# A change to a kernel

A Trainium2 kernel in raw Bass. Each change is traced through the code before it is run; then its result is given, and at the end why.

## The inputs

From the reference program:

~~~python
kernel_name = 'mk_gps_d2_gnn_r32_f79c3d'
~~~

The reference program's inputs, by name, type and shape:

~~~text
x: float32 [625, 256]
src: int32 [20000]
dst: int32 [20000]
L0_gnn_W: float32 [4, 256, 64]
L0_gnn_a_src: float32 [4, 64]
L0_gnn_a_dst: float32 [4, 64]
L0_mix_kln_weight: float32 [8, 1, 32]
L0_mix_kln_bias: float32 [8, 1, 32]
L0_mix_vln_weight: float32 [8, 1, 32]
L0_mix_vln_bias: float32 [8, 1, 32]
L0_ffn_Wr: float32 [256, 8]
L0_ffn_br: float32 [8]
L0_ffn_W1: float32 [8, 256, 256]
L0_ffn_b1: float32 [8, 256]
L0_ffn_g1: float32 [8, 256]
L0_ffn_be1: float32 [8, 256]
L0_ffn_m1: float32 [8, 256]
L0_ffn_v1: float32 [8, 256]
L0_ffn_W2: float32 [8, 256, 256]
L0_ffn_b2: float32 [8, 256]
L0_ffn_g2: float32 [8, 256]
L0_ffn_be2: float32 [8, 256]
L0_ffn_m2: float32 [8, 256]
L0_ffn_v2: float32 [8, 256]
L0_ffn_Wo: float32 [8, 256, 256]
L0_ffn_bo: float32 [8, 256]
L1_gnn_W1: float32 [256, 512]
L1_gnn_b1: float32 [512]
L1_gnn_W2: float32 [512, 512]
L1_gnn_b2: float32 [512]
L1_gnn_W3: float32 [512, 512]
L1_gnn_b3: float32 [512]
L1_gnn_Wfc: float32 [512, 256]
L1_gnn_bfc: float32 [256]
L1_mix_Wq: float32 [256, 8, 256]
L1_mix_bq: float32 [8, 256]
L1_mix_Wk: float32 [256, 8, 256]
L1_mix_bk: float32 [8, 256]
L1_mix_Wv: float32 [256, 8, 256]
L1_mix_bv: float32 [8, 256]
L1_mix_Wo: float32 [8, 256, 256]
L1_mix_bo: float32 [256]
L1_mix_proj: float32 [256, 256]
L1_mix_W1: float32 [256, 256]
L1_mix_bias1: float32 [256]
L1_mix_W2: float32 [256, 256]
L1_mix_bias2: float32 [256]
L1_mix_g1: float32 [256]
L1_mix_beta1: float32 [256]
L1_mix_g2: float32 [256]
L1_mix_beta2: float32 [256]
L1_ffn_router_w1: float32 [256, 128]
L1_ffn_router_b1: float32 [128]
L1_ffn_router_w2: float32 [128, 6]
L1_ffn_router_b2: float32 [6]
L1_ffn_expert_w1: float32 [6, 256, 256]
L1_ffn_expert_b1: float32 [6, 256]
L1_ffn_expert_w2: float32 [6, 256, 256]
L1_ffn_expert_b2: float32 [6, 256]
L1_ffn_expert_w3: float32 [6, 256, 256]
L1_ffn_expert_b3: float32 [6, 256]
~~~

## The kernel

This version passes the check below. Parts that the changes do not touch are left out, as marked.

~~~python
from contextlib import ExitStack
import numpy as np
import concourse.bass as bass
from concourse import mybir
F32 = mybir.dt.float32
F16 = mybir.dt.float16
F32R = mybir.dt.float32r
BF16 = mybir.dt.bfloat16
I32 = mybir.dt.int32
U16 = mybir.dt.uint16
ALU = mybir.AluOpType
ACT = mybir.ActivationFunctionType
# ... lines 13 to 15 left out
T = N // R
D = 256
# ... lines 18 to 40 left out
EARLY = 3
# ... lines 42 to 45 left out
WQ, WK, WV, WO = range(4)
MH, MO = 8, 32
class Own:
    def __init__(self, eng, sem):
        self.eng, self.sem, self.count = eng, sem, 0
    def add(self, instruction):
        self.count += 1
        instruction.then_inc(self.sem, 1)
    def settle(self):
        self.eng.wait_ge(self.sem, self.count)
class Scope:
    def __init__(self, nc, ctx, part):
        self.nc, self.ctx, self.part = nc, ctx, part
    def sb(self, name, shape, dt=F32):
        return self.ctx.enter_context(self.nc.sbuf_tensor(f"{self.part}_{name}", shape, dt))
    def parts(self, name, shape):
        return self.sb(name + "_hi", shape, F32R), self.sb(name + "_lo", shape, F32R)
    def ps(self, name, shape):
# ... lines 64 to 69 stand in the diff
    return ap.rearrange("(a d) -> a d", a=1).to_broadcast([n, ap.shape[0]])
def halves(ap):
    return ap.rearrange("p (c n) -> p c n", c=2)
def rest(engine, parts, whole, at=()):
    hi, lo = parts
    at = at or slice(None)
    return engine.tensor_tensor(lo[at], whole[at], hi[at].bitcast(F32), ALU.subtract)
def first_weight_low(eng, ops, g, entry, whole, m):
    eng.wait_ge(entry.w_hi, m + 1)
    hi, lo = (x[:, m] for x in g.w_parts)
    ops.tensor_tensor(lo, whole[m][:], hi.bitcast(F32), ALU.subtract).then_inc(entry.w_lo, 1)
def product(pe, nc, outs, blocks, left, right, left_low=(), right_low=(), more=False):
# ... lines 82 to 104 left out
def standardize(nc, own, w, nth, src, dst, done):
    own.eng.wait_ge(w.rstd_ready, nth + 1)
# ... lines 107 to 113 left out
def tile_deviations(nc, own, w, eps, var_ready, done):
    for t in range(T):
        own.eng.wait_ge(var_ready, t + 1)
# ... lines 117 to 124 left out
def tile_standardize(nc, own, w, src, dst, t, rstd_ready, done):
    own.eng.wait_ge(rstd_ready, t + 1)
    nc.vector.tensor_scalar(dst[:, t, :], src[:, t, :], w.mv[:, t, 0:1], w.rstd[:, t:t + 1], ALU.subtract, ALU.mult).then_inc(done, 1)
def first_weights_high(act, nc, g, entry, whole):
    for m in range(3):
        nc.scalar.copy(g.w_parts[0][:, m], whole[m][:]).then_inc(entry.w_hi, 1)
def turn_early(pe, nc, g, entry):
    pe.wait_ge(entry.xn, EARLY)
    for k in range(KB):
        for t in range(EARLY):
            mm = nc.tensor.transpose(g.fm[k][:, 1, t * R:(t + 1) * R], g.xn[:, t, k * P:(k + 1) * P], g.ident[0:R, 0:R])
    mm.then_inc(entry.turned, 1)
def turn_late(pe, nc, g, entry, t):
    pe.wait_ge(entry.xn, t + 1)
    for k in range(KB):
        mm = nc.tensor.transpose(g.rt[t - EARLY][:, k * R:(k + 1) * R], g.xn[:, t, k * P:(k + 1) * P], g.ident[0:R, 0:R])
    mm.then_inc(entry.turned, 1)
def late_columns(g, x, t):
    return x[:, :, t * R:(t + 1) * R], g.rt[t - EARLY][:, 0:KB * R].rearrange("p (k n) -> p k n", k=KB)
def split_early_high(act, nc, g, entry):
    act.wait_ge(entry.turned, 1)
    for k in range(KB):
        ins = nc.scalar.copy(g.xT_parts[0][:, k, 0:EARLY * R], g.fm[k][:, 1, 0:EARLY * R])
    ins.then_inc(entry.high, 1)
def split_late_high(act, nc, g, entry, t):
    act.wait_ge(entry.turned, t - EARLY + 2)
    to, src = late_columns(g, g.xT_parts[0], t)
    nc.scalar.copy(to, src).then_inc(entry.high, 1)
def whole_early(act, nc, g, entry):
    act.wait_ge(entry.low, 1)
    for k in range(KB):
        ins = nc.scalar.copy(g.xT[:, k, 0:EARLY * R], g.fm[k][:, 1, 0:EARLY * R])
    ins.then_inc(entry.whole, 1)
def whole_late(act, nc, g, entry, t):
    act.wait_ge(entry.low, t - EARLY + 2)
    to, src = late_columns(g, g.xT, t)
    nc.scalar.copy(to, src).then_inc(entry.whole, 1)
def split_early_low(dve, nc, g, entry):
    dve.wait_ge(entry.high, 1)
    for k in range(KB):
        at = (slice(None), k, slice(0, EARLY * R))
        ins = nc.vector.tensor_tensor(g.xT_parts[1][at], g.fm[k][:, 1, 0:EARLY * R], g.xT_parts[0][at].bitcast(F32), ALU.subtract)
    ins.then_inc(entry.low, 1)
def split_late_low(dve, nc, g, entry, t):
    dve.wait_ge(entry.high, t - EARLY + 2)
    to, src = late_columns(g, g.xT_parts[1], t)
    nc.vector.tensor_tensor(to, src, late_columns(g, g.xT_parts[0], t)[0].bitcast(F32), ALU.subtract).then_inc(entry.low, 1)
def first_product(pe, nc, g, entry, half, f):
    at = slice(half * CH, (half + 1) * CH)
    tiles = 1 if half == 0 else T - EARLY + 1
    if half:
        pe.wait_ge(entry.low, 1)
        if entry.needs_whole:
            pe.wait_ge(entry.whole, 1)
    pe.wait_ge(entry.high, tiles)
    pe.wait_ge(entry.w_hi, 1)
    mm = product(pe, nc, [(g.fm[f][:, half, 0:CH], at)], KB, lambda i, k: g.w_parts[i][:, 0, k, f * P:(f + 1) * P], lambda j, k: g.xT_parts[j][:, k],
                 left_low=(entry.w_lo, 1), right_low=(entry.low, tiles))
# ... lines 183 to 187 left out
def deviation(nc, own, w, nth, eps):
    own.eng.wait_ge(w.var_ready, nth + 1)
# ... lines 190 to 192 left out
def count_mix_and_attend(nc, inp, g):
    with ExitStack() as ctx:
        a = Scope(nc, ctx, "count")
# ... lines 196 to 238 left out
        x_in, edges_in, gat_in, mix_in = (a.sem(n) for n in ("x_in", "edges_in", "gat_in", "mix_in"))
        consts, zeros = a.sem("consts"), a.sem("zeros")
        hot, src_hot, away_ready, split_edges, hot_used, counted, unloaded, decoded = (
            a.sem(n) for n in ("hot", "src_hot", "away_ready", "split_edges", "hot_used", "counted", "unloaded", "decoded"))
        vec = a.sem("vec")
        xn_ready, xt_mm, xt_ready, h_mm, h_ready = (a.sem(n) for n in ("xn_ready", "xt_mm", "xt_ready", "h_mm", "h_ready"))
        dev_ready, sq_ready, kv_in, kv_ready, kv_mm, kv_block, out_mm, base = (
            a.sem(n) for n in ("dev_ready", "sq_ready", "kv_in", "kv_ready", "kv_mm", "kv_block", "out_mm", "base"))
        pool = a.sem("pool")
        score_ready, score_mm, score_copied, score_out = (a.sem(n) for n in ("score_ready", "score_mm", "score_copied", "score_out"))
        rows_in = [a.sem(f"rows_in{h}") for h in range(GH)]
        leaked, scaled, edges_ready, mask_ready, edges_mm, edges_turned, maxed, weighted, turned, tails_mm, tails, used, agg_mm, agg_made = (
            a.sem(n) for n in ("leaked", "scaled", "edges_ready", "mask_ready", "edges_mm", "edges_turned", "maxed", "weighted",
                               "turned", "tails_mm", "tails", "used", "agg_mm", "agg_made"))
        par_in, par_mm, out_counted = a.sem("par_in"), a.sem("par_mm"), a.sem("out_counted")
        tile_var, tile_rstd = a.sem("tile_var"), a.sem("tile_rstd")
        entry = g.entries[0]
# ... lines 256 to 258 left out
        block = ctx.enter_context(nc.Block())
        @block.sync
# ... lines 261 to 281 left out
        @block.gpsimd
        def _(pool_eng):
            own = Own(pool_eng, pool)
# ... lines 285 to 287 left out
            pool_eng.wait_ge(consts, 2)
# ... lines 289 to 306 left out
            pool_eng.wait_ge(sq_ready, 1)
# ... lines 308 to 312 left out
            pool_eng.wait_ge(score_ready, 2)
            nc.gpsimd.tensor_single_scalar(dst_leak[:], g.score_dst[:], -LEAK, ALU.mult).then_inc(leaked, 1)
            pool_eng.wait_ge(xt_ready, 1)
# ... lines 316 to 326 left out
            tile_deviations(nc, own, g, 1e-5, tile_var, tile_rstd)
        @block.vector
        def _(dve):
# ... lines 330 to 427 left out
            def negated_scores(t):
                nth = (0, 1, 3, 2, 4).index(t)
# ... lines 430 to 450 left out
            def finish(t):
# ... lines 452 to 463 left out
                tile_variance(nc, own, g, g.x1, t, tile_var)
# ... lines 465 to 491 left out
            for t in range(EARLY, T):
                split_late_low(dve, nc, g, entry, t)
        @block.scalar
        def _(act):
# ... lines 496 to 603 left out
            standard(EARLY - 1)
            split_early_high(act, nc, g, entry)
            standard(EARLY)
            whole_early(act, nc, g, entry)
            split_late_high(act, nc, g, entry, EARLY)
            standard(T - 1)
            split_late_high(act, nc, g, entry, T - 1)
            for t in range(EARLY, T):
                whole_late(act, nc, g, entry, t)
        @block.tensor
        def _(pe):
            def count(group, i, first=False, last=False):
# ... lines 616 to 624 left out
            def count_group(group, between=None):
                pe.wait_ge(hot, GROUP * group + 1)
                count(group, 0, first=True)
                for i in range(BODIES):
                    if i == 1 and between:
                        between()
                    for j in range(UNROLL):
                        c = i * UNROLL + j + 1
                        pe.wait_ge(hot, GROUP * group + c + 1)
                        if j in SCALAR_HOT and (group, i) != (0, 0):
                            pe.wait_ge(src_hot, (BODIES * group + i - 1) * PER_BODY + SCALAR_HOT.index(j) + 2)
                        count(group, c)
                pe.wait_ge(hot, GROUP * (group + 1))
                count(group, GROUP - 1, last=True)
# ... lines 639 to 739 left out
class Shared:
    def __init__(self, a):
# ... lines 742 to 756 left out
        self.var_ready, self.rstd_ready = a.sem("var_ready"), a.sem("rstd_ready")
class Entry:
    def __init__(self, a, whole):
        self.xn, self.turned, self.high, self.low, self.whole, self.w_hi, self.w_lo, self.fm_done = (
            a.sem(n) for n in ("xn", "turned", "high", "low", "whole", "w_hi", "w_lo", "fm_done"))
        self.needs_whole = whole
# ... lines 763 to 766 left out
def share_first_weights(g, a):
    g.first_w = [a.sb(f"w{m}", [P, KB, D]) for m in range(3)]
    g.first_w_in = a.sem("w_in")
    g.second_w_in = [a.sem(f"second_w_in{m}") for m in range(3)]
# ... lines 771 to 773 left out
def share_heads(g, a, H, KD):
    g.head_raw = [a.sb(f"raw{m}", [P, KB, D]) for m in range(4)]
    g.proj = a.sb("proj", [P, KB, KD])
    g.hb = a.sb("hb", [H, 2, KD])
    g.bo = a.sb("bo", [R, D])
    g.wv_first, g.bv_row = a.sb("wv_first", [P, KD]), a.sb("bv_row", [1, KD])
    g.hb_col = a.sb("hb_col", [P, 2, KB, H])
    g.dinv_row = a.sb("dinv_row", [R, NF])
    g.dinv_nodes = a.nc.dram_tensor("dinv_nodes", (T, R), F32, kind="Internal").ap()
    g.dinv_made, g.dinv_out, g.dinv_in = (a.sem(n) for n in ("dinv_made", "dinv_out", "dinv_in"))
    g.proj_in, g.bias_in, g.head_w_in = a.sem("proj_in"), a.sem("bias_in"), [a.sem(f"w_in{m}") for m in range(4)]
    g.head_wgt = [None, None, *(a.parts(f"w{m}", [P, KB, D]) for m in (WV, WO))]
    g.wv_shifted, g.wv_biased = a.sem("wv_shifted"), a.sem("wv_biased")
    g.head_w_hi = [g.entries[1].w_hi if m == WK else a.sem(f"w_hi{m}") for m in range(4)]
    g.head_w_lo = [g.entries[1].w_lo if m == WK else a.sem(f"w_lo{m}") for m in range(4)]
    g.proj_mm, g.proj_hi, g.proj_lo, g.hb_mm, g.hb_ready = (a.sem(n) for n in ("proj_mm", "proj_hi", "proj_lo", "hb_mm", "hb_ready"))
def load_head_weights(sp, inp, g, h, m):
# ... lines 791 to 795 left out
    if m == WV:
        first = inp["L1_mix_Wv"][0:1, bass.ds(h, 1)].rearrange("b a m -> b (a m)")
        sp.dma_start(g.wv_first[:], first.to_broadcast([P, first.shape[1]])).then_inc(g.head_w_in[m], 16)
        sp.dma_start(g.bv_row[:], inp["L1_mix_bv"][bass.ds(h, 1)]).then_inc(g.head_w_in[m], 16)
def shift_head_values(pool_eng, nc, g, h):
    pool_eng.wait_ge(g.head_w_in[WV], h * 48 + 48)
    raw = g.head_raw[WV]
    nc.gpsimd.tensor_tensor(raw[:], raw[:], g.wv_first[:].unsqueeze(1).to_broadcast(list(raw.shape)), ALU.subtract).then_inc(g.wv_shifted, 1)
# ... lines 804 to 807 left out
def load_heads(sp, inp, g):
    load_head_weights(sp, inp, g, 0, WK)
    load_head_weights(sp, inp, g, 0, WQ)
# ... lines 811 to 816 left out
def share_layer1(g, a):
# ... lines 818 to 820 left out
    g.first_row_bias, g.row_bias_in = a.sb("row_bias", [R, 2 * D]), a.sem("row_bias_in")
# ... lines 822 to 827 left out
def load_gates(sp, inp, g, layer):
    pre, E = f"L{layer}_ffn_", inp[f"L{layer}_ffn_" + EXPERT_WEIGHTS[layer][0]].shape[0]
# ... lines 830 to 840 left out
def run_experts(nc, inp, g, layer, out=None):
# ... lines 842 to 844 left out
    E = W[0].shape[0]
    BEFORE = (E0 // 2 * 48 if top2 else 0, -48)
    PAIRS = E // 2
    BANKS = (T + 1) // 2
    with ExitStack() as ctx:
        a = Scope(nc, ctx, f"ffn{layer}")
# ... lines 851 to 861 left out
        par_col = g.par_col
        rh = a.sb("rh", [P, NF])
        fm, rt, aux = g.fm, g.rt, g.aux
        gate_in, w_in, second_in = g.gate_in[layer], [g.first_w_in, a.sem("w_in1")], g.second_w_in
        entry, after = g.entries[2 if top2 else 0], g.entries[1]
        order_ready, rh_mm, rh_ready, tile_var, tile_rstd = (a.sem(n) for n in ("order_ready", "rh_mm", "rh_ready", "tile_var", "tile_rstd"))
        logit_mm, shifted, exped, gt_mm, gt_ready = (
            a.sem(n) for n in ("logit_mm", "shifted", "exped", "gt_mm", "gt_ready"))
        fm_done, w_hi, w_lo = entry.fm_done, entry.w_hi, entry.w_lo
        fm_free, rt_done, rt_free, hid_hi, hid_lo = (a.sem(n) for n in ("fm_free", "rt_done", "rt_free", "hid_hi", "hid_lo"))
        vec, pool, stored = a.sem("vec"), a.sem("pool"), a.sem("stored")
        projT, HB_AT = w[0][2], EARLY * R + 1
# ... lines 874 to 882 stand in the diff
                sp.wait_ge(second_in[2], 16)
                load_heads(sp, inp, g)
            with sp.Fori(0, PAIRS - 1) as i:
                for s in range(2):
                    for m in range(3):
                        sp.wait_ge(w_lo, i * 6 + (3 * s + m + 1))
                        sp.dma_start(raw[s][m][:], W[m][bass.ds(i * 2 + (2 + s), 1)].rearrange("e (k p) h -> p (e k) h", p=P)).then_inc(w_in[s], 16)
            if not top2:
                sp.wait_ge(g.dinv_made, 1)
                sp.dma_start(g.dinv_nodes.rearrange("t r -> r t"), g.deg[:], allow_slow_non_contiguous=True).then_inc(g.dinv_out, 16)
                sp.wait_ge(g.dinv_out, 16)
                sp.dma_start(g.dinv_row[:, 0:N], spread(g.dinv_nodes.rearrange("t r -> (t r)"), R)).then_inc(g.dinv_in, 16)
            else:
                for t in range(T):
                    sp.wait_ge(rt_free, (E + 1) * BANKS + t + 1)
                    sp.dma_start(rows(out)[:, t], g.x1[:, t]).then_inc(stored, 16)
                sp.wait_ge(stored, 16 * T)
        GATE_IN = 80 if top2 else 48
# ... lines 901 to 906 stand in the diff
            def split_weights(e, s, ms=range(3)):
                for m in ms:
                    pool_eng.wait_ge(w_hi, e * 3 + (m + 1))
                    rest(nc.gpsimd, w[s][m], raw[s][m]).then_inc(w_lo, 1)
            split_weights(1, 1, (1, 2))
            if not top2:
                own.add(nc.gpsimd.tensor_single_scalar(g.deg[:], g.deg[:], 1.0, ALU.add))
                own.settle()
                nc.gpsimd.tensor_tensor(g.deg[:], g.deg[:], g.minus_half[:], ALU.pow).then_inc(g.dinv_made, 1)
            with pool_eng.Fori(0, PAIRS - 1) as i:
                split_weights(i * 2 + 2, 0)
                split_weights(i * 2 + 3, 1)
            if not top2:
# ... lines 920 to 922 left out
                shift_head_values(pool_eng, nc, g, 0)
                for m in (WV, WO, WK, WQ):
                    pool_eng.wait_ge(g.head_w_hi[m], 1)
                    rest(nc.gpsimd, head_wgt[m], g.head_raw[m]).then_inc(g.head_w_lo[m], 1)
                tile_deviations(nc, own, g, 1e-5, tile_var, tile_rstd)
        @block.vector
        def _(dve):
            own = Own(dve, vec)
            def split_weights(e, s, m, first=False):
                if not first:
                    dve.wait_ge(*((fm_done, e * 4 + (2 * m - 6)) if m < 2 else (rt_done, e * BANKS - BANKS)))
# ... lines 934 to 948 left out
            rest(nc.vector, w[1][0], raw[1][0]).then_inc(w_lo, 1)
            for m in range(1, 3):
                split_weights(1, 1, m, first=True)
            nc.vector.memset(cand[:], 0.0).then_inc(rt_free, BANKS)
# ... lines 953 to 1002 left out
            def add_expert(e):
                for b in range(BANKS):
                    dve.wait_ge(rt_done, e * BANKS + (b + 1))
                    dve.wait_ge(rt_free, e * BANKS + (b + 1))
# ... lines 1007 to 1010 left out
                    ins.then_inc(rt_free, 1)
            def add_output_bias(b):
                n = min(2, T - 2 * b)
                dve.wait_ge(rt_done, (E - 1) * BANKS + b + 1)
                dve.wait_ge(rt_free, (E - 1) * BANKS + b + 1)
                to = g.x1[:, 2 * b:2 * b + n]
                nc.vector.tensor_tensor(to, to, rt[b][0:R, 0:n * D].rearrange("p (t d) -> p t d", t=n), ALU.add).then_inc(rt_free, 1)
            def add_last(t):
                dve.wait_ge(rt_done, E * BANKS + t + 1)
                dve.wait_ge(rt_free, (E + 1) * BANKS)
                nc.vector.scalar_tensor_tensor(g.x1[:, t], rt[t % BANKS][0:R, 0:D], gate[:, t, E - 1:E], g.x1[:, t],
                                               ALU.mult, ALU.add).then_inc(rt_free, 1)
            def last_variance(t):
                dve.wait_ge(rt_free, (E + 1) * BANKS + t + 1)
                tile_variance(nc, own, g, g.x1, t, tile_var)
            def expert(e, s, more=True, last=False, between=None):
# ... lines 1027 to 1034 left out
                if last:
                    for b in range(1, BANKS):
# ... lines 1037 to 1058 left out
            else:
# ... lines 1060 to 1062 left out
                    add_last(t)
                    last_variance(t)
                split_early_low(dve, nc, g, after)
                for t in range(EARLY, T):
                    split_late_low(dve, nc, g, after, t)
        @block.scalar
        def _(act):
            def unload(e, m):
                for k in range(KB):
                    act.wait_ge(fm_done, e * 4 + (2 * m + k + 1))
                    at = bass.ds(e + k * E, 1)
                    bias, scale = (par_col[:, m, at], 1.0) if top2 else (g.affine[:, m, 0, at], g.affine[:, m, 1, at])
# ... lines 1075 to 1080 stand in the diff
                act.wait_ge(rh_mm, 1)
                for c in range(2):
                    ins = nc.scalar.activation(rh[:, c * CH:(c + 1) * CH], rt[c][:, 0:CH], ACT.Relu, bias=gate_b1[:])
                ins.then_inc(rh_ready, 1)
            unload(0, 1)
            act.wait_ge(shifted, 1)
            nc.scalar.activation(prob[:], logit[:], ACT.Exp).then_inc(exped, 1)
            unload(1, 0)
            if top2:
                act.wait_ge(shifted, 2)
                nc.scalar.activation(second[:], second[:], ACT.Exp).then_inc(exped, 1)
            with act.Fori(1, E - 2) as e:
# ... lines 1093 to 1105 left out
            if not top2:
                for m in (WK, WQ):
# ... lines 1108 to 1110 left out
            if not top2:
# ... lines 1112 to 1117 left out
                nc.scalar.mul(g.hb_col[:].rearrange("p a k h -> p (a k h)"), fm[0][:, 1, HB_AT:HB_AT + 2 * KB * H], SCALE).then_inc(g.hb_ready, 1)
                for t in range(1, EARLY):
                    standard(t)
                split_early_high(act, nc, g, after)
                for t in range(EARLY, T):
                    standard(t)
                    split_late_high(act, nc, g, after, t)
        @block.tensor
        def _(pe):
            def hidden(e, m, s):
                src = xT_parts if m == 0 else hid_parts[0]
                for f in range(KB):
                    pe.wait_ge(fm_free, e * 4 + (2 * m + f - 1))
                    for n, (i, j) in enumerate(PASSES):
                        if f == 0 and n == 0:
                            pe.wait_ge(w_hi, e * 3 + (m + 1))
                        elif f == 0 and i:
                            pe.wait_ge(w_lo, e * 3 + (m + 1))
# ... lines 1136 to 1144 left out
            def last_layer(e, s, last=False):
                pe.wait_ge(hid_lo, e * 4 + 4)
                pe.wait_ge(w_lo, e * 3 + 3)
                for t in range(T):
                    b, at = (t % BANKS, 0) if last else (t // 2, t % 2 * D)
                    if last:
                        pe.wait_ge(rt_free, E * BANKS + t + 1)
                    elif t % 2 == 0:
                        pe.wait_ge(rt_free, e * BANKS + (b + 1))
                    for n, (i, j) in enumerate(PASSES):
                        for k in range(KB):
                            mm = nc.tensor.matmul(rt[b][0:R, at:at + D], hid_parts[1][j][:, k, t * R:(t + 1) * R], w[s][2][i][:, k],
                                                  start=n == 0 and k == 0, stop=n == 2 and k == KB - 1)
                    if last or t % 2 or t == T - 1:
                        mm.then_inc(rt_done, 1)
            def logits():
                for t in range(T):
                    for k in range(KB):
                        mm = nc.tensor.matmul(aux[0:R, t * E:(t + 1) * E], g.xT[:, k, t * R:(t + 1) * R], gate_w[:, k], start=k == 0, stop=k == KB - 1)
                mm.then_inc(logit_mm, 1)
            pe.wait_ge(gate_in, GATE_IN)
            if not top2:
                logits()
            else:
                for k in range(KB):
                    for c in range(2):
                        mm = nc.tensor.matmul(rt[c][:, 0:CH], gate_w[:, k], g.xT[:, k, c * CH:(c + 1) * CH], start=k == 0, stop=k == KB - 1)
                mm.then_inc(rh_mm, 1)
            hidden(0, 1, 0)
            if top2:
                pe.wait_ge(rh_ready, 1)
                for t in range(T):
                    mm = nc.tensor.matmul(aux[0:R, t * E:(t + 1) * E], rh[:, t * R:(t + 1) * R], gate_w2[:], start=True, stop=True)
                mm.then_inc(logit_mm, 1)
            def pair(e):
# ... lines 1180 to 1202 left out
            for t in range(T):
                if t % 2 == 0:
                    pe.wait_ge(rt_free, (E - 1) * BANKS + t // 2 + 1)
# ... lines 1206 to 1211 left out
            if not top2:
                pe.wait_ge(fm_free, E * 4)
                pe.wait_ge(g.bias_in, 48)
                for i in range(2):
                    for k in range(KB):
                        at = HB_AT + (i * KB + k) * H
                        mm = nc.tensor.transpose(fm[0][:, 1, at:at + H], g.hb[:, i, k * P:(k + 1) * P], g.ident[0:H, 0:H])
                mm.then_inc(g.hb_mm, 1)
                pe.wait_ge(g.proj_lo, 1)
                spare_matmuls(nc, g, aux, 5)
                pe.wait_ge(g.hb_ready, 1)
                turn_early(pe, nc, g, after)
                spare_matmuls(nc, g, aux, 4)
                pe.wait_ge(rt_free, (E + 1) * BANKS + T)
                turn_late(pe, nc, g, after, T - 2)
                for f in range(KB):
                    first_product(pe, nc, g, after, 0, f)
                turn_late(pe, nc, g, after, T - 1)
# ... lines 1230 to 1235 stand in the diff
    EPS = 1e-6 * float(inp["L1_mix_proj"].shape[0]) ** 0.5
    OUT_BANK = (0, 1, 2, 0, 1)
    ROW = D + 2
    UQ, K0, Q0 = 4, 6, 8
    Z0 = 2 * T
    with ExitStack() as ctx:
        a = Scope(nc, ctx, "heads")
        raw, proj, hb, bo = g.head_raw, g.proj, g.hb, g.bo
        shared = [[x[:, m] for x in g.w_parts] for m in range(3)]
        wgt = [shared[1], shared[0], *g.head_wgt[2:]]
        projT = shared[2]
# ... lines 1247 to 1261 left out
        rec = a.sb("rec", [R, T])
        dinv_row, dinv_in = g.dinv_row, g.dinv_in
        fm, rt, aux = g.fm, g.rt, g.aux
        proj_in, bias_in, w_in = g.proj_in, g.bias_in, g.head_w_in
        w_hi, w_lo, entry = g.head_w_hi, g.head_w_lo, g.entries[1]
        wv_shifted = g.wv_shifted
        fm_done = entry.fm_done
        (consts, fm_free, squared, qk_lo,
         summed, aux_done, sqk_ready, uk_done, uk_exp, pk_ready, pq_ready, px_done, px_hi, px_lo, kvt_done,
         kvt_hi, kvt_lo, z_ready, q_sum_ready, kvo_done, kvo_hi, kvo_lo, out_done, out_free, rec_ready, vec, pool,
         adj_ready, adj_hi, adj_lo, agg_mm, agg_hi, restored) = (a.sem(n) for n in (
# ... lines 1273 to 1281 stand in the diff
                    load_head_weights(sp, inp, g, h + 1, m)
            for i, m in enumerate((WK, WQ)):
                sp.wait_ge(w_lo[m], H)
                sp.dma_start(raw[m][:], inp["L1_gnn_W1"].rearrange("(k p) d -> p k d", p=P)[:, :, i * D:(i + 1) * D]).then_inc(w_in[m], 16)
            sp.dma_start(g.first_row_bias[:], spread(inp["L1_gnn_b1"], R)).then_inc(g.row_bias_in, 16)
# ... lines 1287 to 1292 stand in the diff
            nc.gpsimd.memset(pick_first[:].bitcast(F32), 0.0).then_inc(consts, 1)
            pool_eng.wait_ge(consts, 4)
            nc.gpsimd.memset(pick_first[0:1, 0:1].bitcast(F32), 1.0).then_inc(consts, 1)
            for part in range(2):
                nc.gpsimd.memset(kvo[part][:, :, D + 1:ROW].bitcast(F32), 0.0).then_inc(consts, 1)
            def shift_values(h):
                shift_head_values(pool_eng, nc, g, h)
            def weights_low(h, m):
                pool_eng.wait_ge(w_hi[m], h + 1)
                rest(nc.gpsimd, wgt[m], raw[m]).then_inc(w_lo[m], 1)
            def qk_low(h, what, f):
                pool_eng.wait_ge(fm_free, h * 6 + (2 * what + f + 1))
                parts, whole = ((kT_parts, kT), (qT_parts, qT))[what]
                rest(nc.gpsimd, parts, whole, (slice(None), f)).then_inc(qk_lo, 1)
            def next_head(h, with_adjacency=False):
                weights_low(h, WK)
                weights_low(h, WQ)
                shift_values(h)
                if with_adjacency:
                    pool_eng.wait_ge(adj_hi, h)
# ... lines 1313 to 1319 left out
            with pool_eng.Fori(0, T) as h:
                next_head(h + 1, with_adjacency=True)
            with pool_eng.Fori(T, H - 1) as h:
                next_head(h + 1)
            weights_low(H, WK)
            weights_low(H, WQ)
        @block.vector
        def _(dve):
# ... lines 1328 to 1340 left out
            def first_qk_low(what, f):
                dve.wait_ge(fm_free, 2 * what + f + 1)
                parts, whole = ((kT_parts, kT), (qT_parts, qT))[what]
                rest(nc.vector, parts, whole, (slice(None), f)).then_inc(qk_lo, 1)
# ... lines 1345 to 1356 left out
            for t in range(T):
                nc.vector.tensor_tensor(g.att[:, t], g.xn[:, t], bo[:], ALU.add).then_inc(out_free, 1)
# ... lines 1359 to 1369 left out
            def head(h, last=False, with_adjacency=False):
# ... lines 1371 to 1389 left out
                whole = rt[1][:].rearrange("p (k m) -> p k m", k=KB)
                nc.vector.tensor_copy(kvT[0][:], whole).then_inc(kvt_hi, 1)
                dve.wait_ge(kvt_hi, h + 1)
                rest(nc.vector, kvT, whole).then_inc(kvt_lo, 1)
# ... lines 1394 to 1407 left out
                for t in range(T):
                    dve.wait_ge(out_done, h * T + (t + 1))
                    bank = rt[OUT_BANK[t]]
                    nc.vector.reciprocal(rec[:, t:t + 1], bank[0:R, D:D + 1]).then_inc(rec_ready, 1)
                    dve.wait_ge(rec_ready, h * T + (t + 1))
                    dve.wait_ge(out_free, h * T + (t + 1))
                    nc.vector.scalar_tensor_tensor(g.att[:, t], bank[0:R, 0:D], rec[:, t:t + 1], g.att[:, t], ALU.mult, ALU.add).then_inc(out_free, 1)
# ... lines 1415 to 1419 left out
            with dve.Fori(T, H - 1) as h:
                head(h)
            head(H - 1, last=True)
        @block.scalar
        def _(act):
            def weights_high(h, m):
                if m == WV:
                    bias_head_values(act, nc, g, h)
                else:
                    act.wait_ge(w_in[m], h * 16 + 16)
                nc.scalar.copy(wgt[m][0][:], raw[m][:]).then_inc(w_hi[m], 1)
            def unload_qk(h, f, what, bf):
                act.wait_ge(fm_done, h * 6 + (2 * what + f + 1))
                sq, parts, whole = ((k_sq, kT_parts, kT), (q_sq, qT_parts, qT))[what]
                bias = hb_col[:, 1 - what, f, bass.ds(bf, 1)]
                for to, fun, done in ((sq, ACT.Square, squared), (parts[0], ACT.Identity, None), (whole, ACT.Identity, fm_free)):
# ... lines 1436 to 1441 stand in the diff
                    act.wait_ge(fm_done, 2 * what + f + 1)
                    bias = hb_col[:, 1 - what, f, 0:1]
                    nc.scalar.activation(halves(parts[0][:, f]), fm[f][:, :, 0:CH], ACT.Identity, bias=bias, scale=SCALE)
                    nc.scalar.activation(halves(whole[:, f]), fm[f][:, :, 0:CH], ACT.Identity, bias=bias, scale=SCALE).then_inc(fm_free, 1)
                for f in range(KB):
                    act.wait_ge(fm_free, 2 * what + f + 1)
                    nc.scalar.activation(sq[:, f], whole[:, f], ACT.Square).then_inc(squared, 1)
            def features(h, f):
                act.wait_ge(fm_done, h * 6 + (UQ + f + 1))
                nc.scalar.activation(halves(exp_q[:, f]), fm[f][:, :, 0:CH], ACT.Exp).then_inc(fm_free, 1)
            def neighbours_high(f):
                act.wait_ge(agg_mm, KB - f)
                nc.scalar.copy(halves(g.xT_parts[0][:, f]), fm[f][:, :, 0:CH]).then_inc(agg_hi, 1)
            def head(h, last=False, with_adjacency=False):
                weights_high(h + 1, WK)
# ... lines 1457 to 1463 left out
                weights_high(h + 1, WQ)
# ... lines 1465 to 1482 left out
            with act.Fori(T, H - 1) as h:
                head(h)
            head(H - 1, last=True)
            for f in (1, 0):
                neighbours_high(f)
        @block.tensor
        def _(pe):
            def project(h, f, m):
                pe.wait_ge(fm_free, h * 6 + ((2 if m == WQ else 0) + f - 1))
                if f == 0:
                    pe.wait_ge(w_hi[m], h + 1)
                product(pe, nc, both_halves(fm[f]), KB, lambda i, k: wgt[m][i][:, k, f * P:(f + 1) * P], lambda j, k: xT[j][:, k],
                        left_low=(w_lo[m], h + 1)).then_inc(fm_done, 1)
# ... lines 1496 to 1506 left out
            whole = slice(0, D)
            def sum_neighbours(f):
                pe.wait_ge(fm_free, (H - 1) * 6 + UQ + f + 1)
# ... lines 1510 to 1512 left out
            def head(h, last=False):
# ... lines 1514 to 1518 left out
                for t in range(T):
                    if t % 2 == 0:
                        pe.wait_ge(out_free, h * T + (4, 5, 3)[t // 2])
                    mm = product(pe, nc, [(rt[t // 2][0:R, t % 2 * KD:(t % 2 + 1) * KD], whole)], KB,
# ... lines 1523 to 1527 left out
                for k in range(KB):
                    mm = product(pe, nc, [(rt[0][:, k * KD:(k + 1) * KD], whole)], T,
# ... lines 1530 to 1539 left out
                pe.wait_ge(w_lo[WV], h + 1)
                for f in range(KB):
                    mm = product(pe, nc, [(rt[1][:, f * KD:(f + 1) * KD], whole)], KB,
                                 lambda i, k: wgt[WV][i][:, k, f * P:(f + 1) * P], lambda j, k: pxT[j][:, k])
                mm.then_inc(kvt_done, 1)
                if not last:
                    project(h + 1, 0, WK)
                    project(h + 1, 1, WK)
# ... lines 1548 to 1551 left out
                pe.wait_ge(w_lo[WO], h + 1)
                for m in range(KB):
                    mm = product(pe, nc, [(rt[2][:, m * D:(m + 1) * D], whole)], KB,
                                 lambda i, k: kvT[i][:, k, m * P:(m + 1) * P], lambda j, k: wgt[WO][j][:, k])
                mm.then_inc(kvo_done, 1)
                if not last:
                    project(h + 1, 0, WQ)
                else:
                    sum_neighbours(0)
                pe.wait_ge(kvo_lo, h + 1)
                pe.wait_ge(pq_ready, h * 2 + 2)
                for t in range(T):
                    if t >= 3:
                        pe.wait_ge(out_free, h * T + (T + t - 2))
                    product(pe, nc, [(rt[OUT_BANK[t]][0:R, 0:ROW], slice(0, ROW))], KB,
                            lambda i, k: phi_q[i][:, k, t * R:(t + 1) * R], lambda j, k: kvo[j][:, k]).then_inc(out_done, 1)
                if not last:
                    project(h + 1, 1, WQ)
            for f in range(KB):
                project(0, f, WQ)
            pe.wait_ge(consts, 7)
# ... lines 1573 to 1578 stand in the diff
    AGG1, FF, AGG2, H3 = 0, HB, KB + HB, KB + 2 * HB
    WIDE = max(T * DH, HB * NF)
    with ExitStack() as ctx:
        a = Scope(nc, ctx, "conv")
        vecs = a.sb("vecs", [R, 6, D])
        w_ff = [a.sb(f"w_ff{i}", [P, KB, D]) for i in range(2)]
        b_ff = a.sb("b_ff", [P, KB])
        bg, bg3 = [g.first_row_bias, a.sb("bg", [R, DH])], a.sb("bg3", [P, HB])
        raw_a, raw_b = a.sb("raw_a", [P, HB, DH]), a.sb("raw_b", [P, HB, D])
        raw = [None, raw_a[:], raw_a[:], raw_b[:]]
        wg = [[x[:, 0:2].rearrange("p m k d -> p k m d") for x in g.w_parts], a.parts("wg2", [P, HB, DH]), a.parts("wg3", [P, HB, DH]), a.parts("wfc", [P, HB, D])]
        nrm, attT, ffT = g.xn, g.all_edges[:, 0:KB], g.all_edges[:, KB:2 * KB]
# ... lines 1591 to 1593 left out
        hid = [x[0:R, 0:T * DH].rearrange("p (t d) -> p t d", t=T) for x in hid_all]
        h3T = [x[:, 0:HB * NF].rearrange("p (k n) -> p k n", k=HB) for x in hid_all]
        h3_whole = g.xT
        fm, rt, aux = g.fm, g.rt, g.aux
        ff_in, w_in, bias_in = a.sem("ff_in"), [a.sem(f"w_in{i}") for i in range(4)], a.sem("bias_in")
        fm_done, fm_free = a.sem("fm_done"), [a.sem(f"fm_free{b}") for b in range(2)]
        (zeros, w_hi, w_lo, agg_hi, h3_whole_ready, norm_done, att_ready, at_mm, at_ready, ff_mm,
         row_mm, row_added, row_hi, row_lo, vec, pool) = (a.sem(n) for n in (
             "zeros", "w_hi", "w_lo", "agg_hi", "h3_whole_ready", "norm_done", "att_ready", "at_mm",
             "at_ready", "ff_mm", "row_mm", "row_added", "row_hi", "row_lo", "vec", "pool"))
        tile_var, tile_rstd = a.sem("tile_var"), a.sem("tile_rstd")
        entry, E = g.entries[2], inp["L1_ffn_expert_b1"].shape[0]
# ... lines 1606 to 1617 stand in the diff
            for m in range(2):
                sp.dma_start(par[:, m], inp[f"L1_ffn_expert_b{m + 1}"]).then_inc(par_in, 16)
            for i, n in enumerate(("mix_g1", "mix_beta1", "mix_bias2", "mix_g2", "mix_beta2", "gnn_bfc")):
                sp.dma_start(vecs[:, i], spread(inp["L1_" + n], R)).then_inc(ff_in, 16)
            sp.dma_start(b_ff[:], inp["L1_mix_bias1"].rearrange("(k p) -> p k", p=P), allow_slow_non_contiguous=True).then_inc(ff_in, 16)
            for i in range(2):
                sp.dma_start(w_ff[i][:], inp[f"L1_mix_W{i + 1}"].rearrange("(k p) d -> p k d", p=P)).then_inc(ff_in, 16)
            load(3)
            sp.wait_ge(w_lo, 1)
            load(2)
            load_first_weights(sp, inp, g, 1)
            sp.wait_ge(par_mm, 1)
            load_gates(sp, inp, g, 1)
        FF_IN, BIAS_IN = 16 * 9, 16 * 2
# ... lines 1632 to 1637 stand in the diff
                if i in (1, 2):
                    pool_eng.wait_ge(row_lo, T * i)
                for k in range(raw[i].shape[1]):
                    ins = nc.gpsimd.tensor_tensor(wg[i][1][:, k], raw[i][:, k], wg[i][0][:, k].bitcast(F32), ALU.subtract)
                ins.then_inc(w_lo, 1)
                if i == 1:
                    deviation(nc, own, g, nth, 1e-6)
                if i == 2:
                    for m in range(3):
                        first_weight_low(pool_eng, nc.gpsimd, g, entry, g.first_w, m)
            deviation(nc, own, g, nth + 1, 1e-6)
            tile_deviations(nc, own, g, 1e-5, tile_var, tile_rstd)
        @block.vector
        def _(dve):
# ... lines 1652 to 1717 left out
            for t in range(T):
# ... lines 1719 to 1722 left out
                tile_variance(nc, own, g, g.x1, t, tile_var)
            split_early_low(dve, nc, g, entry)
            for t in range(EARLY, T):
                split_late_low(dve, nc, g, entry, t)
        @block.scalar
        def _(act):
            def weights_high(i):
                act.wait_ge(w_in[i], 16)
                nc.scalar.copy(wg[i][0][:], raw[i]).then_inc(w_hi, 1)
            def agg_high(first, f):
                u = first + f
                act.wait_ge(fm_done, u + 1)
                nc.scalar.copy(halves(aggT[0][:, f]), fm[u % 2][:, :, 0:CH]).then_inc(agg_hi, 1)
            def hidden_high(layer):
                for t in range(T):
# ... lines 1738 to 1743 stand in the diff
                agg_high(AGG1, f)
            for n in range(3):
                act.wait_ge(at_mm, n + 1)
                if n < 2:
                    nc.scalar.copy(attT[:, n, 0:4 * R], at_bank[n][:, 0:4 * R]).then_inc(at_ready, 1)
                else:
                    nc.scalar.copy(attT[:, :, 4 * R:N], at_bank[n][:, 0:KB * R].rearrange("p (k j) -> p k j", k=KB)).then_inc(at_ready, 1)
            hidden_high(1)
            act.wait_ge(ff_in, FF_IN)
            for f in range(KB):
                u = FF + f
# ... lines 1755 to 1774 left out
            for t in range(EARLY):
                standard(t)
            split_early_high(act, nc, g, entry)
            standard(EARLY)
            split_late_high(act, nc, g, entry, EARLY)
# ... lines 1780 to 1783 left out
            for t in range(EARLY, T):
                whole_late(act, nc, g, entry, t)
        @block.tensor
        def _(pe):
# ... lines 1788 to 1813 left out
                    outs = next_fm(first + f)
                    product(pe, nc, outs, T, lambda i, t: src[i][:, t, f * P:(f + 1) * P], lambda j, t: g.adj[j][:, t]).then_inc(fm_done, 1)
            def to_rows(layer, blocks, src, w, cols, block_ready):
                def part(t, ks):
                    v = T * layer + t
                    for n, (i, j) in enumerate(PASSES):
                        for k in ks:
                            mm = nc.tensor.matmul(rt[v % 3][0:R, 0:cols], src[i][:, k, t * R:(t + 1) * R], w[j][:, k],
                                                  start=k == 0 and n == 0, stop=k == blocks - 1 and n == len(PASSES) - 1)
                    return mm
                ahead = 2 if layer == 2 else 3
                for t in range(ahead):
# ... lines 1826 to 1831 stand in the diff
                        block_ready(blocks - 2)
                    part(t, range(blocks - 1))
                block_ready(blocks - 1)
                for t in range(ahead):
                    part(t, (blocks - 1,)).then_inc(row_mm, 1)
                for t in range(ahead, T):
                    v = T * layer + t
                    pe.wait_ge(row_added, v - 2)
                    part(t, range(blocks)).then_inc(row_mm, 1)
            def block_of(first):
                def ready(k):
                    pe.wait_ge(fm_free[(first + k) % 2], (first + k) // 2 + 1)
                    if k:
                        pe.wait_ge(fm_free[(first + k - 1) % 2], (first + k - 1) // 2 + 1)
                return ready
            def h3_ready(k):
                pe.wait_ge(row_lo, 2 * T + k + 1)
# ... lines 1849 to 1854 stand in the diff
            for n in range(3):
                for j in range(4 if n < 2 else KB):
                    t, k = (j, n) if n < 2 else (4, j)
                    mm = nc.tensor.transpose(at_bank[n][:, j * R:(j + 1) * R], g.att[:, t, k * P:(k + 1) * P], g.ident[0:R, 0:R])
                mm.then_inc(at_mm, 1)
            pe.wait_ge(w_lo, 1)
            to_rows(1, HB, aggT, wg[1], DH, block_of(AGG1))
            pe.wait_ge(zeros, 1)
            pe.wait_ge(at_ready, 3)
            pe.wait_ge(par_in, 32)
            for m in range(2):
                for k in range(KB):
# ... lines 1867 to 1884 left out
            pe.wait_ge(w_lo, 2)
# ... lines 1886 to 1888 left out
            pe.wait_ge(w_lo, 3)
            pe.wait_ge(att_ready, 4)
            to_rows(2, HB, h3T, wg[3], D, h3_ready)
            spare_matmuls(nc, g, aux, 6)
            for u in (H3 + HB - 2, H3 + HB - 1):
                pe.wait_ge(fm_free[u % 2], u // 2 + 1)
            turn_early(pe, nc, g, entry)
            spare_matmuls(nc, g, aux, 4)
            turn_late(pe, nc, g, entry, T - 2)
            for f in range(KB):
                first_product(pe, nc, g, entry, 0, f)
            turn_late(pe, nc, g, entry, T - 1)
# ... lines 1901 to 1906 stand in the diff
        share_first_weights(g, Scope(nc, ctx, "first"))
        g.par_col = Scope(nc, ctx, "first").sb("par_col", [P, 2, KB * E0])
# ... lines 1909 to 1919 stand in the diff
                share_heads(g, Scope(nc, heads, "first_head"), *inp["L1_mix_bq"].shape)
                run_experts(nc, inp, g, 0)
                run_heads(nc, inp, g)
            convolve(nc, inp, g, 1)
        run_experts(nc, inp, g, 1, out)
def kernel(**inputs):
    import concourse.bacc as bacc
    from concourse.bass_utils import run_bass_kernel_spmd
    nc = bacc.Bacc("TRN2", target_bir_lowering=False, num_devices=1)
    arrays, inp = {}, {}
    for name, value in inputs.items():
        value = np.ascontiguousarray(value)
        arrays[f"in_{name}"] = value
        inp[name] = nc.dram_tensor(f"in_{name}", value.shape, mybir.dt.from_np(value.dtype), kind="ExternalInput").ap()
    out = nc.dram_tensor("out", inputs["x"].shape, F32, kind="ExternalOutput").ap()
    gps_two_layers(nc, inp, out)
    return run_bass_kernel_spmd(nc, [arrays], core_ids=[0]).results[0]["out"]
~~~

## The check

Each version is built for the chip and then run in the instruction-level simulator with its race detector on. The run must end, and the outputs must be finite and agree with the reference within bounds. A version can fail by a data race, a semaphore race, a deadlock, NaN or inf, wrong values, a read of memory that it has not written, or a refusal by the build. The simulator fills memory that was never written with NaN and refuses most reads of bytes that still belong to an earlier tile.

## Change 1, to the kernel above

~~~diff
--- before.py
+++ after.py
@@ -64,6 +64,9 @@
         return self.ctx.enter_context(self.nc.psum_tensor(f"{self.part}_{name}", shape, F32))
     def sem(self, name):
         return self.nc.alloc_semaphore(f"{self.part}_{name}")
+def wait_for_room(eng, g):
+    for sem, count in g.free:
+        eng.wait_ge(sem, count)
 def rows(ap):
     return ap.rearrange("(t p) d -> p t d", p=R)
 def spread(ap, n):
@@ -874,9 +877,10 @@
         head_wgt = None if top2 else [w[0][1], w[0][0], *g.head_wgt[2:]]
         H, KD = inp["L1_mix_bq"].shape
         SCALE = float(KD) ** -0.25
-        block = ctx.enter_context(nc.Block())
+        block = g.block
         @block.sync
         def _(sp):
+            wait_for_room(sp, g)
             for m in range(3):
                 sp.dma_start(raw[1][m][:], W[m][1].rearrange("(k p) h -> p k h", p=P)).then_inc(second_in[m], 16)
             if not top2:
@@ -901,6 +905,7 @@
         @block.gpsimd
         def _(pool_eng):
             own = Own(pool_eng, pool)
+            wait_for_room(pool_eng, g)
             if top2:
                 nc.gpsimd.iota(order[:], [[-1, E]], base=E, channel_multiplier=0,
                                allow_small_or_imprecise_dtypes=True).then_inc(order_ready, 1)
@@ -1075,6 +1080,7 @@
                     for to, done in ((hid_parts[m][0], hid_hi), (hid[m], fm_free)):
                         nc.scalar.activation(halves(to[:, k]), fm[k][:, :, 0:CH], ACT.Relu,
                                              bias=bias, scale=scale).then_inc(done, 1)
+            wait_for_room(act, g)
             unload(0, 0)
             act.wait_ge(gate_in, GATE_IN)
             if top2:
@@ -1230,6 +1236,7 @@
                 spare_matmuls(nc, g, aux, 2)
                 for f in range(KB):
                     first_product(pe, nc, g, after, 1, f)
+        g.free = [(rt_free, (E + 1) * BANKS + T)]
 def run_heads(nc, inp, g):
     H, KD = inp["L1_mix_bq"].shape
     SCALE = float(KD) ** -0.25
@@ -1273,9 +1280,10 @@
              "consts", "fm_free", "squared", "qk_lo", "summed", "aux_done", "sqk_ready", "uk_done", "uk_exp",
              "pk_ready", "pq_ready", "px_done", "px_hi", "px_lo", "kvt_done", "kvt_hi", "kvt_lo", "z_ready", "q_sum_ready", "kvo_done", "kvo_hi",
              "kvo_lo", "out_done", "out_free", "rec_ready", "vec", "pool", "adj_ready", "adj_hi", "adj_lo", "agg_mm", "agg_hi", "restored"))
-        block = ctx.enter_context(nc.Block())
+        block = g.block
         @block.sync
         def _(sp):
+            wait_for_room(sp, g)
             with sp.Fori(0, H - 1) as h:
                 for m in (WK, WQ, WV, WO):
                     sp.wait_ge(w_lo[m], h + 1)
@@ -1287,6 +1295,7 @@
         @block.gpsimd
         def _(pool_eng):
             own = Own(pool_eng, pool)
+            wait_for_room(pool_eng, g)
             nc.gpsimd.memset(dinv_row[:, N:NF], 0.0).then_inc(consts, 1)
             nc.gpsimd.memset(minus[:], -0.5).then_inc(consts, 1)
             nc.gpsimd.memset(minus_all[:].bitcast(F32), -0.5).then_inc(consts, 1)
@@ -1436,6 +1445,7 @@
                     ins = nc.scalar.activation(halves(to[:, f]), fm[f][:, :, 0:CH], fun, bias=bias, scale=SCALE)
                     if done:
                         ins.then_inc(done, 1)
+            wait_for_room(act, g)
             for what in range(2):
                 sq, parts, whole = ((k_sq, kT_parts, kT), (q_sq, qT_parts, qT))[what]
                 for f in range(KB):
@@ -1573,6 +1583,8 @@
             with pe.Fori(0, H - 1) as h:
                 head(h)
             head(H - 1, last=True)
+        g.free = [(out_free, (H + 1) * T), (w_lo[WK], H + 1), (w_lo[WQ], H + 1)]
+        g.last_out = [(out_free, H * T + OUT_BANK.index(b, 2) + 1) for b in range(3)]
 def convolve(nc, inp, g, nth):
     DH = inp["L1_gnn_W2"].shape[0]
     HB = DH // P
@@ -1606,12 +1618,14 @@
         par = g.all_edges[0:E, 2 * KB, 0:2 * D].rearrange("e (m d) -> e m d", m=2)
         par_in, par_mm, par_ready = a.sem("par_in"), a.sem("par_mm"), a.sem("par_ready")
         FIRST_W_IN = (E0 // 2 + 1) * 48
+        HEADS, last_out = inp["L1_mix_bq"].shape[0], g.last_out
         at_bank, ff_bank = (rt[2], rt[0], aux), (aux, rt[0], rt[2])
-        block = ctx.enter_context(nc.Block())
+        block = g.block
         @block.sync
         def _(sp):
             def load(i):
                 sp.dma_start(raw[i], inp["L1_gnn_" + ("W1", "W2", "W3", "Wfc")[i]].rearrange("(k p) d -> p k d", p=P)).then_inc(w_in[i], 16)
+            wait_for_room(sp, g)
             load(1)
             sp.dma_start(bg[1][:], spread(inp["L1_gnn_b2"], R)).then_inc(bias_in, 16)
             sp.dma_start(bg3[:], inp["L1_gnn_b3"].rearrange("(k p) -> p k", p=P), allow_slow_non_contiguous=True).then_inc(bias_in, 16)
@@ -1632,6 +1646,7 @@
         @block.gpsimd
         def _(pool_eng):
             own = Own(pool_eng, pool)
+            wait_for_room(pool_eng, g)
             nc.gpsimd.memset(attT[:, :, N:NF], 0.0).then_inc(zeros, 1)
             for i in range(1, 4):
                 pool_eng.wait_ge(w_hi, i)
@@ -1738,6 +1753,7 @@
                     v = T * layer + t
                     act.wait_ge(row_added, v + 1)
                     nc.scalar.activation(hid[0][:, t], row[:, v % 2], ACT.Relu).then_inc(row_hi, 1)
+            wait_for_room(act, g)
             hidden_high(0)
             weights_high(1)
             for f in range(HB):
@@ -1826,6 +1842,8 @@
                     v = T * layer + t
                     if v >= 3:
                         pe.wait_ge(row_added, v - 2)
+                    if layer == 0:
+                        pe.wait_ge(*last_out[t])
                     if layer == 1 and t < 2:
                         pe.wait_ge(at_ready, t + 1)
                     if t == 0:
@@ -1849,6 +1867,8 @@
             def agg_in_parts(end):
                 pe.wait_ge(fm_free[(end - 1) % 2], (end + 1) // 2)
                 pe.wait_ge(fm_free[end % 2], end // 2)
+            for m in (WK, WQ):
+                pe.wait_ge(g.head_w_lo[m], HEADS + 1)
             to_rows(0, KB, g.xT_parts, wg[0], DH, lambda k: None)
             spread_hidden(AGG1, 0)
             pe.wait_ge(att_ready, 1)
@@ -1901,6 +1921,7 @@
             spare_matmuls(nc, g, aux, 2)
             for f in range(KB):
                 first_product(pe, nc, g, entry, 1, f)
+        g.free = [(tile_var, T)]
 def gps_two_layers(nc, inp, out):
     with ExitStack() as ctx:
         g = Shared(Scope(nc, ctx, "g"))
@@ -1909,11 +1930,13 @@
         gates = Scope(nc, ctx, "gates")
         g.gate_w, g.gate_b, g.gate_b3 = gates.sb("w", [P, KB, E0]), gates.sb("b", [R, E0]), gates.sb("b3", [E0, D])
         g.gate_in = [gates.sem(f"in{layer}") for layer in range(2)]
+        g.free = []
         g.entries = [Entry(Scope(nc, ctx, f"entry{i}"), whole) for i, whole in enumerate((True, False, True))]
         with nc.cleanup_on_exit():
             with ExitStack() as early:
                 share_attention(g, Scope(nc, early, "early"))
                 count_mix_and_attend(nc, inp, g)
+        g.block = ctx.enter_context(nc.Block())
         with ExitStack() as layer1:
             share_layer1(g, Scope(nc, layer1, "layer1"))
             with ExitStack() as heads:
~~~

### Trace

1. Hunks in order.
- `wait_for_room(eng, g)`: waits for every `(sem, count)` in `g.free`.
- `run_experts`: `block = g.block`. `wait_for_room` is added to sync, gpsimd and scalar, not to vector or tensor. At the end `g.free = [(rt_free, (E + 1) * BANKS + T)]`.
- `run_heads`: the same block and the same three engines. `g.free` becomes `out_free` at (H+1)T and `w_lo[WK]`, `w_lo[WQ]` at H+1. `g.last_out` holds three `out_free` counts.
- `convolve`: the same block and three engines. PE gains `pe.wait_ge(*last_out[t])` in layer 0 and two waits for `g.head_w_lo[m]` at `HEADS + 1`. `g.free = [(tile_var, T)]`.
- `gps_two_layers`: `g.free = []`, and one Block is entered after the counting part. Three block boundaries disappear: experts 0 to heads, heads to convolve, convolve to experts 1.

2. What goes with each removed block is the join of all engines at its end. Every cross-engine order at those three places now needs a semaphore. The counting part still ends before the new block is entered, and `g.free` is empty there, so experts 0 starts as before.

3. Boundary experts 0 to heads, room for SBUF. Can `rt_free` reach (E+1)·BANKS+T? T=5 from `OUT_BANK`, so BANKS=3. The memset gives 3, E experts give 3E, and `add_last` gives 5, total 3(E+1)+5. The final `add_last` waits for `rt_done` at E·BANKS+5, so PE has finished its `hid_parts` and `w` reads. The count is reachable and covers the old expert buffers. Vector has its own order after `add_last`.

4. PSUM at this boundary. Late transposes use `rt[0]` and `rt[1]`, read by `split_late_high` and `split_late_low`. In heads, PE waits for `out_free` at 4 before the first printed `rt[0]` write in `head`. The first five increments come from vector's `out_free` additions, placed after its `split_late_low`, which waited for `high`. `Entry(..., False)` for entry 1 means no whole copy has to be covered. These printed writes are ordered; the left-out PE lines cannot be judged.

5. Boundary heads to convolve. Are the `last_out` counts right? `OUT_BANK.index(b, 2)` gives 3, 4, 2 for banks 0, 1, 2, so the counts are HT+4, HT+5, HT+3. In the last head tile t brings `out_free` to HT+t+1, and the last users of banks 0, 1, 2 are tiles 3, 4, 2. They match. `to_rows` uses `rt[v % 3]` with v=t for layer 0 and `ahead` 3, so all three banks are covered.

6. The first weights of convolve are `g.w_parts[:, 0:2]`. `wgt[WK]` is `shared[0]` and `wgt[WQ]` is `shared[1]`. `weights_low(H, WK)` and `weights_low(H, WQ)` bring each `w_lo` to H+1 and wait for `w_hi` at H+1. The added PE waits therefore cover high and low parts.

7. `to_rows(0, KB, g.xT_parts, ...)` reads what `neighbours_high` writes on scalar, plus the low part. Does `out_free` cover both? Only if vector makes the low part, waiting for `agg_hi`, before the output loop. The deciding vector lines are left out, so this stays open.

8. Boundary convolve to experts 1, SBUF. `tile_var` at T comes after vector's last row addition into `g.x1`. Buffers of the convolution are then done with as far as printed lines show: PE's remaining work reads `g.xn`, `g.w_parts` and `g.xT_parts`. Sync, gpsimd and scalar wait for it.

9. The same boundary, shared memory on PE, which has no `wait_for_room`. Scalar's tail in convolve is `for t in range(EARLY, T): whole_late(act, nc, g, entry, t)`. With EARLY=3 these are t=3 and t=4. Each waits for `entry.low` at 2 or 3, reads `g.rt[0]` or `g.rt[1]`, writes `g.xT[:, :, t*R:(t+1)*R]`, and increments `whole` to 2 or 3 (`whole_early` made it 1).

10. What does PE wait for after that point? Its convolve tail is `turn_late(T - 1)`, spare matmuls and `first_product(..., 1, f)`. That waits for `low` at 1, `whole` at 1 (entry 2 has `needs_whole` True), `high` at 3 and `low` at 3 through `right_low=(entry.low, tiles)`. None implies `whole` 2 or 3: `low` is vector's, made from `high`, and scalar issues both highs before `whole_late`. The `low` value 3 that releases PE is the very value that releases `whole_late(T - 1)`.

11. PE's next code is experts 1: `pe.wait_ge(gate_in, GATE_IN)`, then for `top2` `nc.tensor.matmul(rt[c][:, 0:CH], gate_w[:, k], g.xT[:, k, c * CH:(c + 1) * CH], ...)`. The first part writes `rt[0]` and `rt[1]`, the banks that `whole_late` reads, and the moving operands take in the late columns it writes. Could `gate_in` bring the order? It counts the DMAs of `load_gates`, which sync issues after `par_mm`, earlier in the convolution; its printed gate is not `whole`. Could scalar's `wait_for_room` help? It holds scalar, not PE. The body of `load_gates` is partly unseen, but its caller is placed well before.

12. So two accesses are unordered: the PE read of `g.xT` late columns against the scalar write, and the PE write of `rt[0]`/`rt[1]` against the scalar read. The Trainium skill's page on PSUM says two engines on the same bank and quadrant at once collide and the hardware does not arbitrate; its overview says engines synchronize only through semaphores. Before the change, the end of the convolve block joined scalar with PE. Longer matmuls in `first_product` may hide it in time, but they are not an order.

13. Other risks. Reusing one Block for several functions per engine depends on builder behaviour not shown. No added count is unreachable, if the functions run when declared, so no deadlock follows. The earliest supported fault is the missing order between `whole_late` and the gate matmuls of experts 1; step 7 could yield an earlier one of the same kind. The forecast is a data race reported by the detector.

Verdict before the run: it fails with a data race (chance of passing: 12 in 100).

### Result

The version failed with a data race.

~~~text
PsumBankConflict: PSUM bank conflict (core 0): PE WRITE(g_rt0) and the earlier Activation READ(g_rt0) both use PSUM bank 4, partitions 0-31, and nothing orders them: the earlier instruction is Activation instruction #595 and engine PE is only synchronized with Activation instructions through #594.
Prior Instruction I-5635 : ACT TensorCopy wait:S[entry2_low]>=2 out=[dt.float32@g_xT_set+375:[[1256, 128], [628, 2], [1, 125]]] in=[dt.float32@g_rt0_set:[[512, 128], [1, 250]]]  update:S[entry2_whole]++1
Current Instruction I-6747 :  PE Matmult wait:S[gates_in1]>=80 out=[dt.float32@g_rt0_set:[[512, 128], [1, 314]]] in=[dt.float32@g_xT_set:[[1256, 128], [1, 314]], dt.float32@g_edges_set+2512:[[3140, 128], [1, 128]]] start_tensor_calc=True stop_tensor_calc=False tile_size=(128, 128) tile_position=(0, 0) 
~~~

## Trying a fix

Steps 9 to 12 found it: I-5635 is `whole_late` at t=3 (`entry2_low` at 2, 250 columns of `g_rt0`), and I-6747 is the first gate matmul, held only by `gates_in1` at 80. PE needs `entry.whole` at `T - EARLY + 1`, 3, covering both banks and `g.xT`.

~~~diff
--- before.py
+++ after.py
@@ -1173,4 +1173,5 @@
                 logits()
             else:
+                pe.wait_ge(entry.whole, T - EARLY + 1)
                 for k in range(KB):
                     for c in range(2):
~~~

`whole_early` adds 1 and the two `whole_late` calls add 2, so 3 is reachable, and scalar needs only `low`, which precedes any experts 1 result. The wait orders both `rt` banks and all late columns of `g.xT`. Vector's reads are already covered by `low` at 3. The remaining risk is a second unordered reuse behind the removed join, in lines left out of experts 1. Chance of passing: 85 in 100.

The patched version passed the check.

The checker raised no fault in this run; the patched version was not run on a chip. The patch cures the fault and keeps the shared block. The forecast's "scalar needs only `low`" is too narrow: `whole_late` also stands behind scalar's earlier code, such as `standard(EARLY)`. None of that needs experts 1.

## Why change 1 failed

A wait orders an access after an earlier one when the awaited count cannot be reached before that earlier access has finished, directly or through a chain of other waits. PE's wait for `whole` at 1 is met before the late copies, and no other wait of PE implies them. The Trainium skill's PSUM page says hardware does not arbitrate a TensorE write against a ScalarE read in one bank and quadrant. A chip could collide whenever the two overlap, or read old `g.xT` columns when PE reads before scalar has written them. Before the change, the block's end joined the engines.

The trace in hindsight. The forecast was right. Steps 9 to 11 decided it: scalar's late whole copies, PE's waits, and the first gate matmul. Step 3 is false in "E experts give 3E": `add_last` handles the last expert, so E-1 experts give 3(E-1) and `add_output_bias` gives 3. The total 3(E+1)+5 still holds. Step 5's counts HT+4, HT+5, HT+3 recount correctly. Step 7 rested on left-out vector lines, and step 4 left unseen PE lines open. The patched version raises no fault at either place, which closes both for the checker only. The `g.xT` overlap of step 12 was not reported separately; the same wait removes it.

To carry over. When a block join between two kernel parts is removed, list each engine's last reads and writes of shared banks and buffers, and check that every conflicting access by another engine in the next part is ordered after them, by a wait or a chain of waits whose counts take in all of those reads and writes. Check the engines given a new wait as well as those given none, as PE was here.
